# A change to a kernel

A Trainium2 kernel in raw Bass. Each change is traced through the code before it is run; then its result is given, and at the end why.

## The inputs

The reference program's inputs, by name, type and shape:

~~~text
x: float32 [100000, 64]
src: int32 [50000]
dst: int32 [50000]
edge_type_8: int32 [50000]
node_type_4: int32 [100000]
L0_gnn_k_lin: float32 [4, 64, 64]
L0_gnn_q_lin: float32 [4, 64, 64]
L0_gnn_v_lin: float32 [4, 64, 64]
L0_gnn_a_lin: float32 [4, 64, 64]
L0_gnn_rel_att: float32 [8, 64, 64]
L0_gnn_rel_msg: float32 [8, 64, 64]
L0_gnn_rel_pri: float32 [8]
L0_gnn_skip: float32 [4]
L1_gnn_proj_cosim: float32 [64, 64]
L1_gnn_W_ffn: float32 [64, 64]
L1_gnn_b_ffn: float32 [64]
L2_gnn_W0: float32 [64, 128]
L2_gnn_b0: float32 [128]
L2_gnn_W1: float32 [128, 64]
L2_gnn_b1: float32 [64]
L3_gnn_Wq: float32 [64, 64]
L3_gnn_bq: float32 [64]
L3_gnn_Wk: float32 [64, 64]
L3_gnn_bk: float32 [64]
L3_gnn_Wv: float32 [64, 64]
L3_gnn_bv: float32 [64]
L3_gnn_Wo: float32 [64, 64]
L3_gnn_bo: float32 [64]
L3_gnn_Wf: float32 [64, 64]
L3_gnn_bf: float32 [64]
L3_gnn_gamma: float32 [64]
L3_gnn_beta: float32 [64]
~~~

## The kernel

This version passes the check below. Parts that the changes do not touch are left out, as marked.

~~~python
from contextlib import ExitStack
import numpy as np
import concourse.bass as bass
from concourse import mybir
P = 128
D = 64
NODES = 100000
EDGES = 50000
GE = 512
TU = GE // P
U = 3
NG = -(-EDGES // (GE * U)) * U
EP = NG * GE
CH = EP // P
GN = 1024
RN = GN // P
NP = NG * GN
PADN = NODES
TW = 68
FAR = 8388608.0
BIG = 1.7e38
# ... lines 22 to 28 stand in the diff
BF16 = mybir.dt.bfloat16
ALU = mybir.AluOpType
ACT = mybir.ActivationFunctionType
AX = mybir.AxisListType.X
CONST_COLS = [("ident", 128), ("ones", 128), ("heads", 128), ("types", 4), ("rels", 4), ("less_rels", 4), ("eps", 1)]
WEIGHT_COLS = [
    ("q", 256), ("kv", 256), ("att", 256), ("msg", 256), ("pri", 4), ("a", 256), ("skip", 256),
    ("proj", 64), ("ffnT", 64), ("bffn", 1), ("bffn_row", 64),
    ("w0", 128), ("b0", 1), ("w1", 64), ("b1", 1), ("b1_row", 64),
    ("wq", 64), ("bq", 1), ("wk", 64), ("bk", 1), ("wv", 64), ("bv", 1),
# ... lines 39 to 49 left out
class Step:
# ... lines 51 to 54 left out
    def on(self):
        return not isinstance(self.n, int) or 0 <= self.n < NG
    def first(self):
        return isinstance(self.n, int) and self.n == 0
def run_groups(eng, body, u=U, tail=LAST):
    for n in range(NG + tail):
        body(Step(n, n // u, n % u, u))
def wait(eng, sem, value, passed=None):
    if isinstance(value, int) and value <= 0:
        return
    eng.wait_ge(sem, value)
    if passed is not None and not isinstance(value, int):
        eng.sem_inc(passed, 1)
class Chain:
    def __init__(self, eng, sem, step, per):
        self.eng, self.sem, self.base, self.per, self.i = eng, sem, step.n * per, per, 0
    def link(self, ins):
        self.i += 1
        assert self.i <= self.per
        ins.then_inc(self.sem, 1)
        self.eng.wait_ge(self.sem, self.base + self.i)
# ... lines 76 to 83 left out
class Norm:
# ... lines 85 to 120 left out
    def root(self, a, st, eps):
        a.wait_ge(self.summed, st.n + 1)
        a.activation(self.std[:, :], self.ss[:, :], ACT.Sqrt, bias=eps, scale=1.0 / D).then_inc(self.rooted, 1)
# ... lines 124 to 129 left out
class Small:
    def __init__(self, s, name, rows=RN):
# ... lines 132 to 145 left out
    def root(self, a, st, eps):
        a.wait_ge(self.summed, st.n + 1)
        wait(a, self.inverted, st.n)
        a.activation(self.std[:, :], self.ss[:, :], ACT.Sqrt, bias=eps, scale=1.0 / D).then_inc(self.rooted, 1)
# ... lines 150 to 152 left out
class Scope:
# ... lines 154 to 160 left out
    def sb(self, name, shape, dt=F32):
        return self.ctx.enter_context(self.nc.sbuf_tensor(f"{self.tag}_{name}", shape, dt))
    def ps(self, name, shape, dt=F32):
        return self.ctx.enter_context(self.nc.psum_tensor(f"{self.tag}_ps_{name}", shape, dt))
    def sem(self, name):
        self.used.append(self.nc.alloc_semaphore(f"{self.tag}_s_{name}"))
        return self.used[-1]
    def sems(self, name, n=U):
        return [self.sem(f"{name}{i}") for i in range(n)]
    def norm(self, name, rows):
        return Norm(self.sb, self.sem, f"{self.tag}_{name}", rows)
def edge_rows(table, at, width=D):
    return table[bass.ds(at, GE), :].rearrange("(u p) f -> p u f", p=P)
def node_rows(table, at):
    return table[bass.ds(at, GN), :].rearrange("(p j) f -> p j f", j=RN)
def over_parts(row, at, parts):
    return row[bass.ds(at, GE)].partition_broadcast(parts)
class Env:
    pass
def build(nc, x, node_type, src_idx, dst_idx, etype_row, dst_row, chunk_id, edge_id, consts, weights, out):
# ... lines 181 to 185 left out
    e.T0 = dram("t0", [NP, TW])
    e.XD = dram("xd", [EP, TW])
# ... lines 188 to 201 left out
    with ExitStack() as ctx:
        keep = Scope(nc, ctx, "keep")
        e.pe_passed, e.sp_passed, e.pool_passed = [keep.sem(f"{n}_passed") for n in ("pe", "sp", "pool")]
        e.cst = keep.sb("consts", [P, CONST_W])
        e.wts = keep.sb("weights", [P, WEIGHT_W])
        e.C = {n: e.cst[:, a:b] for n, (a, b) in CONST_AT.items()}
        e.W = {n: e.wts[:, a:b] for n, (a, b) in WEIGHT_AT.items()}
        e.relu_b = keep.sb("relu_b", [P, D])
        e.bq8 = keep.sb("bq8", [P, 1])
        e.bfo = keep.sb("bfo", [P, D])
        e.bfo_cent = keep.sb("bfo_cent", [P, D])
        e.bfo_beta = keep.sb("bfo_beta", [P, D])
# ... lines 214 to 219 stand in the diff
        e.scat_ptr = keep.sb("scat_ptr", [P, CH], I32)
        e.scat_out = keep.sb("scat_out", [P, CH], I32)
        e.ptr_pay = keep.sb("ptr_pay", [P, CH, 2])
        e.ptrs = keep.sb("ptrs", [P, CH, 2])
        e.has = keep.sb("has", [P, CH])
        e.gate = keep.sb("gate", [P, CH])
        e.idx1 = keep.sb("idx1", [P, CH], I32)
        e.idxsd = keep.sb("idxsd", [P, CH], I32)
        e.idx2 = keep.sb("idx2", [P, CH], I32)
        e.segc = keep.sb("segc", [P, CH])
        e.segn = keep.sb("segn", [P, CH])
        tables(nc, e, dst_row, chunk_id, edge_id, src_idx, dst_idx, node_type, consts, weights)
        dense(nc, e, NG)
        scores(nc, e)
        softmax(nc, e)
        attend(nc, e)
        difference(nc, e)
        propagate(nc, e)
# ... lines 238 to 244 stand in the diff
        dst = s.sb("dst", [P, CH], I32)
        prv = s.sb("prev", [P, CH], I32)
        nxt = s.sb("next", [P, CH], I32)
        eid = s.sb("eid", [P, CH])
        eid_major = s.sb("eid_major", [P, CH])
# ... lines 250 to 252 left out
        ends = s.sb("ends", [P, P])
        carry = s.sb("carry", [P, 1])
        sig = s.sb("sig", [P, 256])
        row_sum = s.sb("row_sum", [P, 1])
        b1_cent, left, wide, total = [s.sb(n, [P, D]) for n in ("b1_cent", "left", "wide", "total")]
# ... lines 258 to 266 stand in the diff
        loaded, chain, turned, carried, stored, back = [s.sem(n) for n in
# ... lines 268 to 275 stand in the diff
                pool.dma_start(e.gather0[:, :, 0:TU], src_idx).then_inc(idx_in, 16)
                pool.dma_start(e.gather0[:, :, TU:2 * TU], dst_idx).then_inc(idx_in, 16)
                pool.dma_start(eid_major[:, :], edge_id).then_inc(idx_in, 16)
                wait(pool, meta_done, 1, e.pool_passed)
                rows_of = lambda t: t.rearrange("(p j) -> p j", j=CH)
# ... lines 281 to 283 left out
                wait(pool, stored, 48, e.pool_passed)
# ... lines 285 to 289 left out
            def _(sp):
                chunks = lambda off: dst_row[off:off + EP].rearrange("(p j) -> p j", j=CH)
                sp.dma_start(e.wts[:, :], weights).then_inc(weights_in, 16)
                sp.dma_start(dst[:, :], chunks(1)).then_inc(loaded, 16)
                sp.dma_start(prv[:, :], chunks(0)).then_inc(loaded, 16)
# ... lines 295 to 322 stand in the diff
                    ins.then_inc(chain, 1)
                    v.wait_ge(chain, n[0])
                v.wait_ge(loaded, 80)
                link(v.tensor_tensor(e.segc[:, :], dst[:, :], prv[:, :], ALU.is_equal))
                link(v.tensor_tensor(e.segn[:, :], dst[:, :], nxt[:, :], ALU.is_equal))
# ... lines 328 to 342 left out
                for half in range(2):
                    link(v.tensor_copy(e.a_pair[half * D:(half + 1) * D, :, :], a_types[:, :, half, :]))
                    link(v.tensor_copy(e.msg_twice[:, :, half, :], e.W["msg"].rearrange("p (c m) -> p c m", c=4)))
# ... lines 346 to 353 left out
                link(v.tensor_tensor(e.bfo_beta[:, :], e.bfo[:, :], e.W["beta"], ALU.add))
                for to, w in ((e.W["wfx"][:, 0:D], e.W["wfx"][:, 0:D]), (e.W["wob"][:, 0:D], e.W["wob"][:, 0:D]),
                              (e.W["wf2"][:, 0:D], e.W["wf2"][:, 0:D]), (e.W["wf2"][:, P:P + D], e.W["wf2"][:, P:P + D]),
                              (e.bfo_cent[:, :], e.bfo[:, :])):
                    link(v.tensor_reduce(row_sum[:, :], w, AX, ALU.add))
                    link(v.tensor_scalar(row_sum[:, :], row_sum[:, :], 1.0 / D, None, ALU.mult))
                    link(v.tensor_scalar(to, w, row_sum[:, 0:1], None, ALU.subtract))
                link(v.tensor_copy(e.w1_pair[:, 0, :], e.W["w1"]))
                link(v.tensor_reduce(row_sum[:, :], e.W["w1"], AX, ALU.add))
                link(v.tensor_scalar(row_sum[:, :], row_sum[:, :], 1.0 / D, None, ALU.mult))
                link(v.tensor_scalar(e.w1_pair[:, 1, :], e.W["w1"], row_sum[:, 0:1], None, ALU.subtract))
                link(v.tensor_reduce(row_sum[:, :], e.W["b1_row"], AX, ALU.add))
# ... lines 366 to 373 stand in the diff
                        link(v.tensor_copy(piece[:, :], left[:, :]))
                        link(v.tensor_copy(wide[:, :], piece[:, :]))
                        link(v.tensor_tensor(left[:, :], left[:, :], wide[:, :], ALU.subtract))
# ... lines 377 to 392 stand in the diff
                v.tensor_copy(e.ptr_pay[:, :, 0], eid_major[:, :])
                v.tensor_copy(e.ptr_pay[:, :, 1], ps_major[2][:, :])
                link(v.tensor_copy(dstf[:, :, :], e.gather0[:, :, TU:2 * TU]))
                v.scalar_tensor_tensor(out=by_group(e.scat_out[:, :]), in0=by_group(ps_major[0][:, :]), scalar=FAR,
                                       in1=dstf[:, :, :], op0=ALU.mult, op1=ALU.add)
                link(v.tensor_scalar(by_group(tmp[:, :]), dstf[:, :, :], TW / 2.0, TW / 2.0 - 1.0, ALU.mult, ALU.add))
# ... lines 399 to 413 left out
class Dense:
    PARTS = 4
    ON_V = 4
    def __init__(self, s, e, first, count):
        self.s, self.e, self.first, self.count = s, e, first, count
        slots = lambda name, n=U: [s.sb(f"d{name}_{i}", [P, RN, D]) for i in range(n)]
        one = lambda name: s.sb(f"d{name}", [P, RN, D])
        self.xin, self.x2, self.c2, self.h2, self.x3, self.h3, self.x4 = [
# ... lines 422 to 427 left out
        self.ps_hid = [s.ps(f"dhid{half}", [P, GE]) for half in range(2)]
        self.ps_m, self.ps_h = s.ps("dm", [P, RN, 2, D]), s.ps("dh", [P, RN, 2, D])
        self.n2, self.n3, self.n4 = Small(s, "dn2"), Small(s, "dn3"), Small(s, "dn4")
        self.x_in, self.h2_out, self.h3_out, self.x4_out = [s.sems(n) for n in ("dxi", "dh2o", "dh3o", "dx4o")]
# ... lines 432 to 437 left out
        self.rows = lambda b: b.unsqueeze(1).broadcast_to([P, RN, D])
    def on(self, b):
        return 0 <= b.n < self.count
    def at(self, b):
        return (self.first + b.n) * GN
    def steps(self):
        return self.count + 4
    def sync(self, sp, st):
        if self.on(st):
            wait(sp, self.x2_done, st.n - (U - 1), self.e.sp_passed)
            sp.dma_start(self.xin[st.s][:, :, :], node_rows(self.e.x, self.at(st))).then_inc(self.x_in[st.s], 16)
        b = st.back(2)
        if self.on(b):
            wait(sp, self.h2_done, b.n + 1, self.e.sp_passed)
            sp.dma_start(node_rows(self.e.U2, self.at(b) + EP), self.h2[b.s][:, :, :]).then_inc(self.h2_out[b.s], 16)
        b = st.back(4)
        if self.on(b):
            wait(sp, self.h3_done, b.n + 1, self.e.sp_passed)
            wait(sp, self.h3_rows, b.n + 1, self.e.sp_passed)
            sp.dma_start(node_rows(self.e.U3, self.at(b) + EP), self.h3[b.s][:, :, :]).then_inc(self.h3_out[b.s], 16)
        b = st.back(6)
        if self.on(b):
            wait(sp, self.x4_done, b.n + 1, self.e.sp_passed)
            sp.dma_start(node_rows(self.e.out, self.at(b)), self.x4[b.s][:, :, :]).then_inc(self.x4_out[b.s], 16)
    def sync_end(self, sp):
        for sems in (self.h2_out, self.h3_out, self.x4_out):
            for i in range(U):
                wait(sp, sems[i], 16 * len(range(i, self.count, U)), self.e.sp_passed)
    def vector(self, v, st, part):
        e, d, f, f1, g = self.e, st, st.back(2), st.back(3), st.back(4)
        n2, n3, n4 = self.n2, self.n3, self.n4
        if part == 0:
            if self.on(f1):
                n3.recip(v, f1)
            if self.on(d):
                v.wait_ge(self.x_in[d.s], 16 * (d.k + 1))
                wait(v, self.x3_done, d.n - (U - 1))
                v.tensor_tensor(self.x2[d.s][:, :, :], self.xin[d.s][:, :, :], self.rows(e.relu_b[:, :]), ALU.add).then_inc(self.x2_done, 1)
            if self.on(f1):
                k = RN - self.ON_V
                v.wait_ge(n3.inverted, f1.n + 1)
                wait(v, self.h3_out[f1.s], 16 * f1.k)
                v.scalar_tensor_tensor(out=self.h3[f1.s][:, k:RN, :], in0=self.c3[f1.n % 2][:, k:RN, :], scalar=0.0,
                                       in1=n3.rstd[:, k:RN].unsqueeze(2).broadcast_to([P, RN - k, D]),
# ... lines 482 to 526 left out
    def scalar(self, a, st, part):
# ... lines 528 to 535 left out
        if part == 0:
# ... lines 537 to 540 left out
            if self.on(f1):
                scale_rows(self.n3, self.c3[f1.n % 2], self.h3, f1, self.h3_out, self.h3_done, RN - self.ON_V)
# ... lines 543 to 552 left out
        if part == 2:
# ... lines 554 to 556 left out
            if self.on(d1):
                for half in range(2):
                    a.wait_ge(self.hid_ready, 2 * d1.n + half + 1)
                    a.activation(self.hid[:, half, :], self.ps_hid[half][:, :], ACT.Relu, bias=e.W["b0"]).then_inc(self.hid_kept, 1)
            if self.on(d):
                self.n2.root(a, d, eps)
        if part == 3:
            if self.on(d):
                scale_rows(self.n2, self.c2[d.s], self.h2, d, self.h2_out, self.h2_done, RN)
            if self.on(f):
                self.n3.root(a, f, eps)
    def tensor(self, pe, st, part):
# ... lines 569 to 575 left out
        if part == 0:
            if self.on(m2):
# ... lines 578 to 580 left out
                for j in range(RN):
                    a, c = j % 2, j // 2
                    if j % 4 == 0:
                        pe.matmul(self.ps_m[:, j:j + 4, :, :], e.ones3[:, :], e.bias_m[:, :, :, :], start=True, stop=False,
# ... lines 585 to 598 left out
        if part == 2:
            if self.on(d):
                wait(pe, self.t2_kept, d.n + 1, passed)
                for half in range(2):
                    wait(pe, self.hid_kept, 2 * (d.n - 1) + half + 1, passed)
                    pe.matmul(self.ps_hid[half][:, :], e.W["w0"][64 * half:64 * half + 64, :],
                              self.h2t[64 * half:64 * half + 64, :], start=True, stop=True).then_inc(self.hid_ready, 1)
            if self.on(f):
# ... lines 607 to 609 left out
                for bank in range(2):
                    pe.matmul(self.ps_h[:, 4 * bank:4 * bank + 4, :, :], e.ones3[:, :], e.bias_h[:, :, :, :],
# ... lines 612 to 618 left out
def dense(nc, e, count):
    with ExitStack() as ctx:
        s = Scope(nc, ctx, "den")
        den = Dense(s, e, 0, count)
        ptr_out = s.sem("ptr_out")
        XU = 6
# ... lines 625 to 631 stand in the diff
        with nc.Block() as block:
# ... lines 633 to 638 stand in the diff
                                            oob_is_err=False).then_inc(ptr_out, 16)
                wait(pool, ptr_out, 16 * CH, e.pool_passed)
                for k, b in enumerate(early):
                    i = k % XU
                    wait(pool, xd_out[i], 16 * (k // XU), e.pool_passed)
                    for u in range(TU):
                        pool.indirect_dma_start(xd[i][:, u, :], None, e.T0,
                                                bass.IndirectOffsetOnAxis(ap=e.gather0[:, b, TU + u:TU + u + 1], axis=0),
                                                bounds_check=NP - 1, oob_is_err=False).then_inc(gathered[i], 16)
            @block.sync
# ... lines 649 to 654 stand in the diff
                        sp.dma_start(edge_rows(e.XD, early[k] * GE, TW), xd[i][:, :, :]).then_inc(xd_out[i], 16)
                den.sync_end(sp)
                for i in range(XU):
                    wait(sp, xd_out[i], 16 * len(range(i, len(early), XU)), e.sp_passed)
            @block.vector
# ... lines 660 to 673 left out
def scores(nc, e):
    with ExitStack() as ctx:
# ... lines 676 to 678 left out
        xg = [s.sb(f"xg{i}", [P, R, TW]) for i in range(U)]
# ... lines 680 to 683 left out
        et = [s.sb(f"et{i}", [P, GE], I32) for i in range(U)]
# ... lines 685 to 693 left out
        gathered, et_in, h_out, xd_in, v_out = [s.sems(n) for n in ("g", "et", "ho", "xd", "vo")]
        dst_in, xd_out = s.sems("di"), s.sems("xdo")
# ... lines 696 to 702 left out
        with nc.Block() as block:
            @block.gpsimd
            def _(pool):
                def body(st):
                    b = st
                    i = b.s
                    wait(pool, h_done, b.n - (U - 1), e.pool_passed)
                    wait(pool, ptr_c, b.n - (U - 1), e.pool_passed)
                    for u in range(TU):
                        pool.indirect_dma_start(xg[i][:, u, :], None, e.T0,
                                                bass.IndirectOffsetOnAxis(ap=e.gather0[:, b.n, u:u + 1], axis=0),
                                                bounds_check=NP - 1, oob_is_err=False).then_inc(gathered[i], 16)
                    if b.n in LATE:
                        wait(pool, type_kept, b.n - (U - 1), e.pool_passed)
                        wait(pool, xd_out[i], 16 * (late_of(b.n) - 1), e.pool_passed)
                        for u in range(TU):
                            pool.indirect_dma_start(xg[i][:, TU + u, :], None, e.T0,
                                                    bass.IndirectOffsetOnAxis(ap=e.gather0[:, b.n, TU + u:TU + u + 1], axis=0),
                                                    bounds_check=NP - 1, oob_is_err=False).then_inc(dst_in[i], 16)
                run_groups(pool, body, U, 0)
            @block.sync
            def _(sp):
                def body(st):
                    if st.on():
                        wait(sp, q_used, st.n - (U - 1), e.sp_passed)
                        sp.dma_start(et[st.s][:, :], over_parts(e.etype_row, st.n * GE, P)).then_inc(et_in[st.s], 16)
                        if st.n not in LATE:
                            wait(sp, h_done, st.n - (U - 1), e.sp_passed)
                            wait(sp, type_kept, st.n - (U - 1), e.sp_passed)
                            wait(sp, xd_out[st.s], 16 * late_of(st.n), e.sp_passed)
                            sp.dma_start(xg[st.s][:, TU:R, :], edge_rows(e.XD, st.n * GE, TW)).then_inc(xd_in[st.s], 16)
                    b = st.back(1)
                    if b.on() and b.n in LATE:
                        wait(sp, dst_in[b.s], 16 * TU * late_of(b.n), e.sp_passed)
                        sp.dma_start(edge_rows(e.XD, b.n * GE, TW), xg[b.s][:, TU:R, :]).then_inc(xd_out[b.s], 16)
                    if b.on():
                        wait(sp, h_done, b.n + 1, e.sp_passed)
                        sp.dma_start(edge_rows(e.U1, b.n * GE + EP), hid[b.s][:, 0:TU, :]).then_inc(h_out[b.s], 16)
                    b = st.back(3)
                    if b.on():
                        wait(sp, kv_kept, b.n + 1, e.sp_passed)
                        sp.dma_start(e.VT[:, bass.ds(b.n * GE, GE)], kv[b.s][D:P, :]).then_inc(v_out[b.s], 16)
                run_groups(sp, body, U, 3)
                for b in range(NB):
                    n = min(P, CH - b * P)
                    wait(sp, rows_kept, 2 * b + 2, e.sp_passed)
                    for to, rows in ((e.logit, lrows), (e.dtype_row, trows)):
                        sp.dma_start(to[b * P * P:(b * P + n) * P].rearrange("(r p) -> r p", p=P), rows[0:n, b, :]).then_inc(l_out, 16)
                wait(sp, l_out, 32 * NB, e.sp_passed)
                for sems in (h_out, v_out):
                    for i in range(U):
                        wait(sp, sems[i], 16 * (NG // U), e.sp_passed)
                for i in range(U):
                    wait(sp, xd_out[i], 16 * late_of(NG - U + i), e.sp_passed)
            @block.vector
            def _(v):
                def body(st):
# ... lines 760 to 788 left out
                    if st.on():
                        nrm.sumsq(v, st)
                        v.tensor_copy(e.ptrs[:, bass.ds(st.n * TU, TU), :], xg[st.s][:, 0:TU, TW - 2:TW]).then_inc(ptr_c, 1)
                        wait(v, hx_done, st.n)
                        c.put(v.tensor_tensor(onehot[:, :, :], e.C["types"].unsqueeze(1).broadcast_to([P, R, 4]),
# ... lines 794 to 806 left out
                run_groups(v, body, U, 3)
            @block.scalar
            def _(a):
                def body(st):
                    d, b, g = st.back(1), st.back(2), st.back(4)
                    def keep(side):
# ... lines 813 to 819 left out
                    if d.on():
                        keep(0)
                    if st.on():
                        nrm.square(a, st)
                        a.copy(tmajor[:, bass.ds(st.n * TU, TU)], xg[st.s][:, TU:R, D]).then_inc(type_kept, 1)
                    if d.on():
                        keep(1)
                    if g.on():
                        a.wait_ge(l_ready, g.n + 1)
                        a.copy(lmajor[:, bass.ds(g.n * TU, TU)], ps_l[:, :]).then_inc(l_kept, 1)
                    if st.on():
                        nrm.root(a, st, e.C["eps"])
                run_groups(a, body, U, 4)
# ... lines 833 to 838 left out
            def _(pe):
# ... lines 840 to 876 left out
                run_groups(pe, body, U, 4)
                wait(pe, l_kept, NG)
                wait(pe, type_kept, NG)
# ... lines 880 to 884 left out
def softmax(nc, e):
    with ExitStack() as ctx:
# ... lines 887 to 897 left out
        local, turned, row_done, back, alpha_done = [s.sem(n) for n in ("local", "turned", "row", "back", "alpha")]
        max_done = s.sem("maxd")
        with nc.Block() as block:
            @block.sync
            def _(sp):
                sp.dma_start(lg[:, :], e.logit.rearrange("(p j) -> p j", j=CH)).then_inc(loaded, 16)
                wait(sp, alpha_done, 1, e.sp_passed)
                sp.dma_start(e.alpha.rearrange("(p j) -> p j", j=CH), a1[:, :]).then_inc(stored, 16)
                wait(sp, stored, 16, e.sp_passed)
# ... lines 907 to 914 left out
            def _(pe):
                for i in range(4):
# ... lines 917 to 923 left out
                    row = carried[0:1, 0:P] if i % 2 == 0 else carried[0:1, 1:P + 1]
                    pe.matmul(ps_c[:, :], row, e.C["ones"][0:1, 0:1], start=True, stop=True).then_inc(back, 1)
# ... lines 926 to 928 left out
                def link(ins):
                    n[0] += 1
                    ins.then_inc(chain, 1)
                    v.wait_ge(chain, n[0])
# ... lines 933 to 990 left out
def attend(nc, e):
    with ExitStack() as ctx:
# ... lines 993 to 1007 left out
        v_in, et_in, al_in, same_in, dty_in, xd_in, h_out, xh_out = [
            s.sems(n) for n in ("v", "et", "al", "sa", "dt", "xd", "ho", "xho")]
        vx_done, m_ready, am_done, agg_done, aggx_done, y_ready, x1_kept, h_done, turned, kept = [
            s.sem(n) for n in ("vx", "mr", "am", "ag", "agx", "yr", "x1", "h", "tu", "kept")]
        with nc.Block() as block:
            @block.sync
            def _(sp):
                def body(st):
                    i, at = st.s, st.n * GE
                    if st.on():
                        wait(sp, vx_done, st.n - (U - 1), e.sp_passed)
                        for half in range(2):
                            sp.dma_start(vin[i][half * D:(half + 1) * D, :], e.VT[:, bass.ds(at, GE)]).then_inc(v_in[i], 16)
                        sp.dma_start(et[i][:, :], over_parts(e.etype_row, at, P)).then_inc(et_in[i], 16)
                    b = st.back(1)
                    if b.on():
                        wait(sp, aggx_done, b.n - (U - 1), e.sp_passed)
                        sp.dma_start(al[b.s][:, :], over_parts(e.alpha, b.n * GE, P)).then_inc(al_in[b.s], 16)
                        sp.dma_start(same[b.s][:, :], over_parts(e.same_prev, b.n * GE, P)).then_inc(same_in[b.s], 16)
                        sp.dma_start(dty[b.s][:, :], over_parts(e.dtype_row, b.n * GE, P)).then_inc(dty_in[b.s], 16)
                        wait(sp, y_ready, b.n - (U - 1), e.sp_passed)
                        sp.dma_start(xd[b.s][:, :, :], edge_rows(e.XD, b.n * GE, TW)).then_inc(xd_in[b.s], 16)
# ... lines 1030 to 1083 left out
            def _(a):
                def body(st):
# ... lines 1086 to 1099 left out
                    if t.on():
                        a.wait_ge(kept, t.n + 1)
                        a.dma_start(e.XH1[:, bass.ds(t.n * GE, GE)], xh[t.s][:, :]).then_inc(xh_out[t.s], 16)
# ... lines 1103 to 1111 left out
                for sems in (h_out, xh_out):
                    for i in range(U):
                        a.wait_ge(sems[i], 16 * (NG // U))
# ... lines 1115 to 1143 left out
def gather(pool, table, idx_all, gat, gathered, st, pos, rows, rest=None, rested=None):
# ... lines 1145 to 1153 left out
def difference(nc, e):
    with ExitStack() as ctx:
# ... lines 1156 to 1174 left out
        gathered, hd_in, same_in, sd_out = [s.sems(n) for n in ("g", "hd", "sa", "so")]
# ... lines 1176 to 1179 left out
        cleared, fin, tot_done, n_ready, gate_done, rooted, clip_done = [
            s.sem(n) for n in ("clr", "fin", "td", "nr", "gd", "rt", "cl")]
        pos = lambda st: st.n * -1 + (NG - 1)
        with nc.Block() as block:
            @block.gpsimd
            def _(pool):
                def body(st):
                    wait(pool, turned, st.n - (U - 1), e.pool_passed)
                    wait(pool, sq1, st.n - (U - 1), e.pool_passed)
                    gather(pool, e.U1, e.idx1, hs, gathered, st, pos(st), 2 * EP)
                run_groups(pool, body, U, 0)
            @block.sync
            def _(sp):
                def body(st):
                    if st.on():
                        i, at = st.s, pos(st) * GE
                        wait(sp, sd_done, st.n - (U - 1), e.sp_passed)
                        sp.dma_start(hd[i][:, :], e.XH1[0:D, bass.ds(at, GE)]).then_inc(hd_in[i], 16)
                        sp.dma_start(same[i][:, :], over_parts(e.same_next, at, D)).then_inc(same_in[i], 16)
                    b = st.back(4)
                    if b.on():
                        wait(sp, b_kept, b.n + 1, e.sp_passed)
                        sp.dma_start(edge_rows(e.SD, pos(b) * GE), sdr[b.s][:, :, :]).then_inc(sd_out[b.s], 16)
                run_groups(sp, body, U, 4)
                for i in range(U):
                    wait(sp, sd_out[i], 16 * (NG // U), e.sp_passed)
            @block.vector
            def _(v):
                v.memset(nacc[D:P, :, :], 0.0).then_inc(cleared, 1)
# ... lines 1209 to 1239 left out
                def link(ins):
                    n[0] += 1
                    ins.then_inc(fin, 1)
                    v.wait_ge(fin, n[0])
                v.wait_ge(sq1, NG)
                v.wait_ge(sq2, NG)
# ... lines 1246 to 1250 left out
                v.wait_ge(c_kept, NG)
# ... lines 1252 to 1256 left out
            def _(a):
                def body(st):
# ... lines 1259 to 1262 left out
                    if st.on():
                        a.wait_ge(gathered[st.s], 16 * TU * (st.k + 1))
                        wait(a, sq1, st.n)
                        a.activation(junk_s[:, :, :], hs[st.s][:, :, :], ACT.Square,
                                     accum_out=nacc[:, 0, bass.ds(st.n, 1)]).then_inc(sq1, 1)
# ... lines 1268 to 1271 left out
                    if st.on():
                        a.wait_ge(hb_done, st.n + 1)
                        wait(a, sq2, st.n)
                        a.activation(junk_d[:, :], hb[st.s][:, :], ACT.Square,
                                     accum_out=nacc[0:D, 1, bass.ds(st.n, 1)]).then_inc(sq2, 1)
                    if b.on():
                        a.wait_ge(c_ready, b.n + 1)
                        a.copy(e.gate[:, bass.ds(pos(b) * TU, TU)], ps_c[:, :]).then_inc(c_kept, 1)
                a.wait_ge(cleared, 1)
# ... lines 1281 to 1315 left out
def propagate(nc, e):
    with ExitStack() as ctx:
# ... lines 1318 to 1331 left out
        gathered, same_in, x1_in, x2_out, h2_out = [s.sems(n) for n in ("g", "sa", "x1", "x2", "h2")]
        gm_done, turned, agg_done, f_ready, relu_done, x2_done, x_ready, h_done = [
            s.sem(n) for n in ("gm", "tu", "ag", "fr", "rd", "xd", "xr", "hd")]
        with nc.Block() as block:
            @block.gpsimd
            def _(pool):
                def body(st):
                    wait(pool, gm_done, st.n - (U - 1), e.pool_passed)
                    gather(pool, e.SD, e.idxsd, gat, gathered, st, st.n, EP, rest, rested)
                run_groups(pool, body, U, 0)
            @block.sync
            def _(sp):
                def body(st):
                    b = st.back(1)
                    if b.on():
                        wait(sp, agg_done, b.n - (U - 1), e.sp_passed)
                        sp.dma_start(same[b.s][:, :], over_parts(e.same_prev, b.n * GE, D)).then_inc(same_in[b.s], 16)
                    b = st.back(3)
                    if b.on():
                        wait(sp, x2_done, b.n - (U - 1), e.sp_passed)
                        sp.dma_start(x1[b.s][:, :], e.XH1[D:P, bass.ds(b.n * GE, GE)]).then_inc(x1_in[b.s], 16)
                    b = st.back(5)
                    if b.on():
                        wait(sp, x2_done, b.n + 1, e.sp_passed)
                        sp.dma_start(e.X2T[:, bass.ds(b.n * GE, GE)], x2[b.s][:, :]).then_inc(x2_out[b.s], 16)
                run_groups(sp, body, U, 5)
                for i in range(U):
                    wait(sp, x2_out[i], 16 * (NG // U), e.sp_passed)
# ... lines 1360 to 1401 left out
            def _(a):
                def body(st):
                    b, g = st.back(3), st.back(6)
                    if g.on():
                        nrm.square(a, g)
                        nrm.root(a, g, e.C["eps"])
                    if b.on():
                        a.wait_ge(f_ready, b.n + 1)
                        wait(a, x2_done, b.n - (U - 1))
                        a.activation(ffn[b.s][:, :], ps_f[:, :], ACT.Relu, bias=e.W["bffn"][0:D, :]).then_inc(relu_done, 1)
                    if g.on():
                        a.wait_ge(h_done, g.n + 1)
                        a.dma_start(edge_rows(e.U2, g.n * GE), h2[g.s][:, :, :]).then_inc(h2_out[g.s], 16)
                run_groups(a, body, U, 6)
                for i in range(U):
                    a.wait_ge(h2_out[i], 16 * (NG // U))
            @block.tensor
            def _(pe):
                def body(st):
                    d, f, x = st.back(1), st.back(3), st.back(5)
                    if d.on():
                        i = d.s
                        wait(pe, gm_done, d.n + 1, e.pe_passed)
                        wait(pe, agg_done, d.n - (U - 1), e.pe_passed)
                        for u in range(TU):
                            m = pe.transpose(ps_t[i][:, u * P:(u + 1) * P], gm[i][:, u, :], e.C["ident"])
                        m.then_inc(turned, 1)
                    if f.on():
                        wait(pe, agg_done, f.n + 1, e.pe_passed)
                        wait(pe, relu_done, f.n, e.pe_passed)
                        pe.matmul(ps_f[:, :], e.W["ffnT"][0:D, :], agg[f.s][:, :], start=True, stop=True).then_inc(f_ready, 1)
                    if x.on():
                        wait(pe, x2_done, x.n + 1, e.pe_passed)
                        wait(pe, nrm.centered, x.n - (U - 1), e.pe_passed)
                        for u in range(TU):
                            m = pe.transpose(ps_x[x.s][:, u, :], x2[x.s][:, u * P:(u + 1) * P], e.C["ident"][0:D, 0:D])
                        m.then_inc(x_ready, 1)
                run_groups(pe, body, U, 5)
def mlp(nc, e):
    with ExitStack() as ctx:
# ... lines 1442 to 1459 left out
        gathered, own_in, same_in, x2_in, h_out, xh_out = [s.sems(n) for n in ("g", "own", "sa", "x2", "ho", "xo")]
# ... lines 1461 to 1463 left out
        with nc.Block() as block:
            @block.gpsimd
            def _(pool):
                def body(st):
                    wait(pool, t_ready, st.n - (U - 1), e.pool_passed)
                    gather(pool, e.U2, e.idx2, gat, gathered, st, st.n, EP + NP, rest, rested)
                run_groups(pool, body, U, 0)
            @block.sync
            def _(sp):
                def body(st):
                    if st.on():
                        i, at = st.s, st.n * GE
                        wait(sp, o_ready, st.n - (U - 1), e.sp_passed)
                        sp.dma_start(own[i][:, :, :], edge_rows(e.U2, at)).then_inc(own_in[i], 16)
                        wait(sp, agg_done, st.n - (U - 1), e.sp_passed)
                        sp.dma_start(same[i][:, :], over_parts(e.same_prev, at, D)).then_inc(same_in[i], 16)
                    b = st.back(2)
                    if b.on():
                        wait(sp, x3_done, b.n - (U - 1), e.sp_passed)
                        sp.dma_start(x2[b.s][:, :], e.X2T[:, bass.ds(b.n * GE, GE)]).then_inc(x2_in[b.s], 16)
# ... lines 1484 to 1528 left out
            def _(a):
                def body(st):
                    d, g, t = st.back(2), st.back(5), st.back(6)
                    if t.on():
                        a.dma_start(edge_rows(e.U3, t.n * GE), hx[t.s][:, :, 0:D]).then_inc(h_out[t.s], 16)
                    if d.on():
                        a.wait_ge(h1_ready, d.n + 1)
                        a.activation(hid[:, :], ps_1[:, :], ACT.Relu, bias=e.W["b0"]).then_inc(hid_done, 1)
                    if t.on():
                        a.wait_ge(hx_turned, t.n + 1)
                        wait(a, xh_out[t.s], 16 * t.k)
                        a.copy(xh[t.s][:, :], ps_h[:, :]).then_inc(kept, 1)
                    if g.on():
                        nrm.square(a, g)
                    if t.on():
                        a.wait_ge(kept, t.n + 1)
                        a.dma_start(e.XH3[:, bass.ds(t.n * GE, GE)], xh[t.s][:, :]).then_inc(xh_out[t.s], 16)
                    if g.on():
                        nrm.root(a, g, e.C["eps"])
                    if g.on():
                        a.wait_ge(h_done, g.n + 1)
                run_groups(a, body, U, 6)
                for sems in (h_out, xh_out):
                    for i in range(U):
                        a.wait_ge(sems[i], 16 * (NG // U))
# ... lines 1554 to 1591 left out
def heads(nc, e):
    with ExitStack() as ctx:
# ... lines 1594 to 1615 left out
        gathered, xl_in, same_in, x4_out = [s.sems(n) for n in ("g", "xl", "sa", "xo")]
# ... lines 1617 to 1621 left out
        with nc.Block() as block:
            @block.gpsimd
            def _(pool):
                def body(st):
                    if st.on():
                        wait(pool, turned, st.n - (U - 1), e.pool_passed)
                        gather(pool, e.U3, e.idx2, gat, gathered, st, pos(st), EP + NP)
                    b = st.back(5)
                    if b.on():
                        i = b.s
                        wait(pool, x4_done, b.n + 1, e.pool_passed)
                        for u in range(TU):
                            c = pos(b) * TU + u
                            pool.indirect_dma_start(e.out, bass.IndirectOffsetOnAxis(ap=e.scat_out[:, c:c + 1], axis=0),
                                                    x4[i][:, u, :], None, bounds_check=NP - 1,
                                                    oob_is_err=False).then_inc(x4_out[i], 16)
                run_groups(pool, body, U, 5)
                for i in range(U):
                    wait(pool, x4_out[i], 16 * TU * (NG // U), e.pool_passed)
            @block.sync
            def _(sp):
                def body(st):
                    if st.on():
                        i, at = st.s, pos(st) * GE
                        wait(sp, xb_done, st.n - (U - 1), e.sp_passed)
                        sp.dma_start(xl[i][:, :], e.XH3[:, bass.ds(at, GE)]).then_inc(xl_in[i], 16)
                        wait(sp, wv_done, st.n - (U - 1), e.sp_passed)
                        sp.dma_start(same[i][:, :], over_parts(e.same_next, at, P)).then_inc(same_in[i], 16)
# ... lines 1650 to 1717 left out
            def _(a):
                a.preload_act_table_set("natural_log_exp_and_others")
                def body(st):
# ... lines 1721 to 1729 left out
                    if c.on():
                        a.wait_ge(wv_done, c.n + 1)
                        a.activation(lnz[D:P, :], wv[c.s][D:P, :], ACT.Ln, bias=e.C["ones"][D:P, 0:1]).then_inc(lnz_done, 1)
                    if g.on():
                        a.wait_ge(nrm.summed, g.n + 1)
                        a.activation(nrm.std[:, :], nrm.ss[:, :], ACT.Ln, bias=e.C["eps"], scale=1.0 / D).then_inc(lnc, 1)
# ... lines 1736 to 1742 left out
                    if st.on():
                        a.wait_ge(q_ready, st.n + 1)
                        wait(a, prod_done, st.n - (U - 1))
                        a.activation(qt[st.s][:, :], ps_q[:, :], ACT.Identity, bias=e.bq8[0:D, :], scale=1.0 / 8.0).then_inc(q_kept, 1)
# ... lines 1747 to 1750 left out
                    if st.on():
                        a.wait_ge(v_ready, st.n + 1)
                        wait(a, wz_done, st.n - (U - 1))
                        a.activation(vt[st.s][:, :], ps_v[:, :], ACT.Identity, bias=e.W["bv"][0:D, :]).then_inc(v_kept, 1)
# ... lines 1755 to 1798 left out
    put("types", np.tile(np.arange(4, dtype=np.float32), (P, 1)))
# ... lines 1800 to 1805 left out
    def put(name, a, row=0, col=0):
# ... lines 1807 to 1813 left out
    for half in range(2):
# ... lines 1815 to 1827 left out
    for half in range(2):
# ... lines 1829 to 1834 left out
    put("b1_row", np.tile(np.asarray(i["L2_gnn_b1"])[None], (P, 1)))
# ... lines 1836 to 1841 left out
    for half in range(2):
# ... lines 1843 to 1880 left out
~~~

## The check

Each version is built for the chip and then run in the instruction-level simulator with its race detector on. The run must end, and the outputs must be finite and agree with the reference within bounds. A version can fail by a data race, a semaphore race, a deadlock, NaN or inf, wrong values, a read of memory that it has not written, or a refusal by the build. The simulator fills memory that was never written with NaN and refuses most reads of bytes that still belong to an earlier tile. The race detector takes semaphore waits and drains, with what follows from them, as order. Queue order serves between TensorE's matmuls and transposes, except in the row-tile case below; on another engine it does not order a compute instruction's write after an earlier compute instruction's read, whatever the distance. It also counts as data races, when nothing orders them, two engines on one PSUM bank and 32-partition quadrant, reads included; two matmuls from different row tiles of one tiling mode into one bank and quadrant; and two Pool instructions in which different Q7 cores both read or both write the same 16 partitions, the cores being counted from each operand's start partition. A wait on an engine's compute instruction covers its earlier compute instructions. Most reads of SBUF or PSUM bytes last written under another tensor's name are refused, padding included.

## Change 1, to the kernel above

~~~diff
--- before.py
+++ after.py
@@ -22,7 +22,7 @@
 EPS = 1e-5
 LAST = 2
 REST = 128
-EARLY = 56
+EARLY = 26
 LATE = [b for b in range(NG) if b * (NG - EARLY) // NG != (b + 1) * (NG - EARLY) // NG]
 F32 = mybir.dt.float32
 I32 = mybir.dt.int32
@@ -214,6 +214,7 @@
         e.a_pair = keep.sb("a_pair", [P, 2, D])
         e.msg_twice = keep.sb("msg_twice", [P, 4, 2, D])
         e.bias_h, e.bias_m = keep.sb("bias_h", [P, TU, 2, D], BF16), keep.sb("bias_m", [P, TU, 2, D], BF16)
+        e.ntypes = keep.sb("types", [P, NG * RN], I32)
         e.ones3 = keep.sb("ones3", [P, P], BF16)
         e.w1_pair = keep.sb("w1_pair", [P, 2, D])
         e.gather0 = keep.sb("gather0", [P, NG, 2 * TU], I32)
@@ -238,7 +239,6 @@
         mlp(nc, e)
         heads(nc, e)
 def tables(nc, e, dst_row, chunk_id, edge_id, src_idx, dst_idx, node_type, consts, weights):
-    UT = 9
     NB = -(-CH // P)
     with ExitStack() as ctx:
         s = Scope(nc, ctx, "tab")
@@ -258,9 +258,6 @@
         piece = s.sb("piece", [P, D], BF16)
         blocks = s.sb("blocks", [P, 3, NB, P])
         dstf = s.sb("dstf", [P, NG, TU])
-        types = s.sb("types", [P, NG * RN], I32)
-        row = [s.sb(f"row{i}", [P, RN, TW]) for i in range(UT)]
-        xin = [s.sb(f"x{i}", [P, RN, D]) for i in range(UT)]
         pt = s.ps("pt", [P, P])
         pc = s.ps("pc", [P, 1])
         ps_major = [s.ps(f"major{i}", [P, CH]) for i in range(3)]
@@ -268,8 +265,7 @@
                                                         ("loaded", "chain", "turned", "carried", "stored", "back")]
         sig_e, weights_in, row_done, meta_done = s.sem("sig_e"), s.sem("weights_in"), s.sem("row_done"), s.sem("meta_done")
         local_done, idx_in, majored = s.sem("local_done"), s.sem("idx_in"), s.sem("majored")
-        x_in, copied, typed, row_out = s.sems("x_in", UT), s.sem("copied"), s.sem("typed"), s.sems("row_out", UT)
-        types_in, cleared = s.sem("types_in"), s.sem("cleared")
+        types_in = s.sem("types_in")
         with nc.Block() as block:
             @block.gpsimd
             def _(pool):
@@ -295,28 +291,14 @@
                 sp.dma_start(nxt[:, :], chunks(2)).then_inc(loaded, 16)
                 sp.dma_start(eid[:, :], chunk_id).then_inc(loaded, 16)
                 sp.dma_start(e.cst[:, :], consts).then_inc(loaded, 16)
-                sp.dma_start(types[:, :], node_type).then_inc(types_in, 16)
-                def body(st):
-                    if st.on():
-                        wait(sp, copied, st.n - (UT - 1), e.sp_passed)
-                        sp.dma_start(xin[st.s][:, :, :], node_rows(e.x, st.n * GN)).then_inc(x_in[st.s], 16)
-                run_groups(sp, body, UT, 0)
+                sp.dma_start(e.ntypes[:, :], node_type).then_inc(types_in, 16)
+                wait(sp, types_in, 16, e.sp_passed)
             @block.scalar
             def _(act):
                 act.wait_ge(weights_in, 16)
                 act.activation(sig[0:D, :], e.W["skip"][0:D, :], ACT.Sigmoid).then_inc(sig_e, 1)
-                def body(st):
-                    if st.on():
-                        act.wait_ge(copied, st.n + 1)
-                        act.wait_ge(typed, st.n + 1)
-                        act.dma_start(node_rows(e.T0, st.n * GN), row[st.s][:, :, :]).then_inc(row_out[st.s], 16)
-                run_groups(act, body, UT, 0)
-                for i in range(UT):
-                    act.wait_ge(row_out[i], 16 * (NG // UT))
             @block.vector
             def _(v):
-                for i in range(UT):
-                    v.memset(row[i][:, :, :], 0.0).then_inc(cleared, 1)
                 n = [0]
                 def link(ins):
                     n[0] += 1
@@ -366,8 +348,7 @@
                 link(v.tensor_scalar(row_sum[:, :], row_sum[:, :], 1.0 / D, None, ALU.mult))
                 link(v.tensor_scalar(b1_cent[:, :], e.W["b1_row"], row_sum[:, 0:1], None, ALU.subtract))
                 link(v.memset(e.ones3[:, :], 1.0))
-                for to, half, bias in ((e.bias_h, 0, e.bfo_cent[:, :]), (e.bias_h, 1, e.bfo_beta[:, :]),
-                                       (e.bias_m, 0, e.W["b1_row"]), (e.bias_m, 1, b1_cent[:, :])):
+                def exact_thirds(to, half, bias):
                     link(v.tensor_copy(left[:, :], bias))
                     link(v.memset(total[:, :], 0.0))
                     for third in range(3):
@@ -377,16 +358,10 @@
                         link(v.scalar_tensor_tensor(out=total[:, :], in0=wide[:, :], scalar=e.C["ident"][:, third:third + 1],
                                                     in1=total[:, :], op0=ALU.mult, op1=ALU.add))
                     link(v.tensor_copy(to[:, :, half, :], total[:, :].unsqueeze(1).broadcast_to([P, TU, D])))
-                link(v.tensor_scalar(e.bq8[:, :], e.W["bq"], 1.0 / 8.0, None, ALU.mult))
-                v.wait_ge(cleared, UT)
-                v.wait_ge(types_in, 16)
-                def body(st):
-                    if st.on():
-                        v.wait_ge(x_in[st.s], 16 * (st.k + 1))
-                        wait(v, row_out[st.s], 16 * st.k)
-                        v.tensor_copy(row[st.s][:, :, 0:D], xin[st.s][:, :, :]).then_inc(copied, 1)
-                        v.tensor_copy(row[st.s][:, :, D], types[:, bass.ds(st.n * RN, RN)]).then_inc(typed, 1)
-                run_groups(v, body, UT, 0)
+                exact_thirds(e.bias_h, 0, e.bfo_cent[:, :])
+                exact_thirds(e.bias_h, 1, e.bfo_beta[:, :])
+                exact_thirds(e.bias_m, 0, e.W["b1_row"])
+                exact_thirds(e.bias_m, 1, b1_cent[:, :])
                 by_group = lambda t: t.rearrange("p (g u) -> p g u", u=TU)
                 v.wait_ge(idx_in, 48)
                 v.wait_ge(majored, 1)
@@ -625,7 +600,12 @@
         early = [b for b in range(NG) if b not in LATE]
         xd = [s.sb(f"xd{i}", [P, TU, TW]) for i in range(XU)]
         gathered, xd_out = s.sems("g", XU), s.sems("xdo", XU)
-        head = count * 66 // 99
+        UT = 14
+        row = [s.sb(f"row{i}", [P, RN, TW]) for i in range(UT)]
+        row_in, row_out, cleared, typed = s.sems("ri", UT), s.sems("ro", UT), s.sem("clr"), s.sem("typed")
+        def rows_at(n):
+            return range(0, UT) if n == 0 else range(min(NG, UT + 7 * (n - 1)), min(NG, UT + 7 * n))
+        head = count * 83 // 99
         def stored_at(n):
             m, of = n - head, count - head
             return range(len(early) * m // of, len(early) * (m + 1) // of) if 0 <= m < of else range(0)
@@ -633,6 +613,17 @@
             @block.gpsimd
             def _(pool):
                 pairs = e.T0.rearrange("n (a b) -> (n a) b", b=2)
+                for i in range(UT):
+                    pool.memset(row[i][:, :, D:TW], 0.0).then_inc(cleared, 1)
+                wait(pool, cleared, UT, e.pool_passed)
+                for n in range(NG):
+                    i = n % UT
+                    wait(pool, row_in[i], 16 * (n // UT + 1), e.pool_passed)
+                    pool.tensor_copy(row[i][:, :, D], e.ntypes[:, n * RN:(n + 1) * RN]).then_inc(typed, 1)
+                    wait(pool, typed, n + 1, e.pool_passed)
+                    pool.dma_start(node_rows(e.T0, n * GN), row[i][:, :, :]).then_inc(row_out[i], 16)
+                for i in range(UT):
+                    wait(pool, row_out[i], 16 * len(range(i, NG, UT)), e.pool_passed)
                 for c in range(CH):
                     pool.indirect_dma_start(pairs, bass.IndirectOffsetOnAxis(ap=e.scat_ptr[:, c:c + 1], axis=0),
                                             e.ptr_pay[:, c, :], None, bounds_check=NP * TW // 2 - 1,
@@ -649,6 +640,9 @@
             def _(sp):
                 for n in range(count + 6):
                     den.sync(sp, den.step(n))
+                    for r in rows_at(n):
+                        wait(sp, row_out[r % UT], 16 * (r // UT), e.sp_passed)
+                        sp.dma_start(row[r % UT][:, :, 0:D], node_rows(e.x, r * GN)).then_inc(row_in[r % UT], 16)
                     for k in stored_at(n):
                         i = k % XU
                         wait(sp, gathered[i], 16 * TU * (k // XU + 1), e.sp_passed)
~~~

### Trace

1. Hunks in order.
   - `EARLY` goes from 56 to 26, so `LATE` changes.
   - `e.ntypes`, I32 [P, NG*RN], joins the keep scope.
   - `UT = 9` is removed from `tables`.
   - `types`, `row`, `xin` leave `tables`.
   - Semaphores `x_in`, `copied`, `typed`, `row_out`, `cleared` leave `tables`; `types_in` stays.
   - The sync engine loads `e.ntypes` and waits on `types_in`; its x loads, the scalar stores to T0 and the vector memsets go.
   - The bias loop becomes `exact_thirds`, called four times.
   - The line that writes `e.bq8` and the vector row-copy loop are removed.
   - `dense` gets 14 `row` buffers, `row_in`, `row_out`, `cleared`, `typed`, `rows_at`, and a new `head`.
   - Pool in `dense` builds the T0 rows before the pointer scatter.
   - Sync in `dense` loads x into the rows.

2. Constants. GE*U is 1536, and 50000/1536 rounds up to 33, so NG = 99, CH = 396, NP = 101376. `LATE` takes b where floor(73b/99) steps: 73 groups, leaving 26 in `early`. `head = 99*83//99 = 83`, `of` = 16. At n = 83 `stored_at` gives range(0, 1), at n = 98 range(24, 26): all 26 are stored once, in order. XU = 6, and Pool gathers slot k after `16 * (k // XU)` of `xd_out`, which Sync supplies in the same order. `late_of` is left out, but it is called with a group number throughout; the printed waits on `xd_out` and `dst_in` have no literal 56 or 43. Nothing printed here breaks with the new split.

3. Does `rows_at` cover each row once? n = 0 gives 0..13; n = 1 gives range(14, 21); n = 2 gives 21..27; n = 12 gives 91..97; n = 13 gives range(98, 99); n = 14 gives range(99, 99), empty. All 99 rows are loaded, and 14 exceeds neither the loop of 105 nor the slots. Closed.

4. Can Sync and Pool wait on each other? Row 0's load waits on value 0, so it issues at once. Pool waits `row_in[0]` at 16, copies, waits `typed` at 1, stores, and `row_out[0]` reaches 16. Row 14 on Sync waits `row_out[0]` at 16*1, which depends only on row 0. Row 50 is slot 8, with load wait 48 and Pool wait 64: the loads so far on slot 8 are rows 8, 22, 36, 50, which is 64. Row 98 is slot 0, with load wait 112 and Pool wait 128. Pool's tail wait on slot 0 is 16*len(0, 14, ..., 98) = 128. Pool needs only these loads until it reaches the scatter, and `den.sync` waits on semaphores named for the dense engines, not on Pool's row work. No cycle appears.

5. Races on `row`. The memset writes `[:, :, D:TW]` while the load writes `[:, :, 0:D]`: columns 64..67 against 0..63, disjoint. The copy to column 64 follows `wait(pool, cleared, UT, ...)`, so the memset is complete. The store reads all 68 columns after `row_in` and `typed` waits. On reuse, is the copy for row 14 ordered after the store of row 0 has read slot 0? Sync waits `row_out[0]` >= 16, then issues the load whose completion Pool waits on at 32; the chain orders it. Two increments of one slot's semaphore are likewise never outstanding together: each load follows the previous store's completion, which itself followed Pool's wait. Every Pool operand starts at partition 0, so the cores keep to their own 16 partitions. Closed.

6. Operand legality. `pool.tensor_copy(row[i][:, :, D], e.ntypes[:, n * RN:(n + 1) * RN])` is [128, 8] to [128, 8], both in SBUF; the Trainium skill bars GpSimd from PSUM only and lists `tensor_copy` among its operations. The conversion from I32 to F32 is in an engine copy, and both row DMAs are F32 to F32 if x is F32, as the removed load into `xin` shows. `e.ntypes` is written by a DMA in `tables`, and Sync now waits `types_in` at 16 before it leaves that block, so the bytes have landed before `dense`.

7. T0 readers. The scatter into `pairs` follows Pool's 14 final `row_out` waits, so the whole of T0 has landed before pointers overwrite columns 66 and 67. Gathers follow `ptr_out` at 16*CH. Removing the scalar-engine stores from `tables` therefore leaves no printed reader early.

8. Space. `row` costs 14*8*68*4 = 30464 bytes and `ntypes` 99*8*4 = 3168 bytes per partition. `Dense` allocations are partly left out, so the total cannot be formed. Twenty-eight DMA semaphores plus two are added to `dense`; its total is not formed either.

9. Bias hunk. `exact_thirds` keeps its body and is called for (bias_h, 0), (bias_h, 1), (bias_m, 0), (bias_m, 1) with the same four sources. The helper tiles are still chained by `link`. The next removed line is not part of any row work:
   `link(v.tensor_scalar(e.bq8[:, :], e.W["bq"], 1.0 / 8.0, None, ALU.mult))`.
   Is it added back anywhere? The diff's added lines name `bq8` nowhere: not in `tables`, not in the new `dense` code.

10. Is `e.bq8` still read? `e.bq8 = keep.sb("bq8", [P, 1])` remains, and `heads` runs `a.activation(qt[st.s][:, :], ps_q[:, :], ACT.Identity, bias=e.bq8[0:D, :], scale=1.0 / 8.0)` for every group. The first trip reads 64 partitions of a tensor in the keep scope, whose bytes no later scope shares. A second writer could stand only in an unchanged left-out line; the printed lines hold none, and the removed one already wrote all 128 partitions with the finished value. So the bias is memory that was never written. If it were let through, the simulator's NaN would enter `qt` through scale * in + bias.

11. Other removals. The waits on `cleared`, `types_in` and `row_out` in `tables` go with the row loop they served. The vector queue continues at `v.wait_ge(idx_in, 48)` with `n` and `chain` counted by `link`, so one link fewer shifts the count consistently.

12. Weighing. The row pipeline closes on counts, order and operands. The lost write of `e.bq8` is certain on every schedule and is met at the first query activation in `heads`. The source of the fault is a read of never-written SBUF. The forecast is a failure by that read, with NaN as the nearest alternative label.

Verdict before the run: it reads memory that it has not written, or goes out of bounds (chance of passing: 4 in 100).

### Result

The version read memory that it had not written, or went out of bounds.

~~~text
RuntimeError: Attempt to read data for sbuf tensor keep_bq8 (id: 9) accessed memory that's uninitialized
~~~

## Trying a fix

Steps 9 and 10 found this fault: the message names `keep_bq8`, the tensor `bq8` of the `keep` scope, as uninitialized. A repair has to write `e.bq8` once in `tables`; after the last `exact_thirds` call, where the removed line stood, `link` orders it.

~~~diff
--- before.py
+++ after.py
@@ -363,4 +363,5 @@
                 exact_thirds(e.bias_m, 0, e.W["b1_row"])
                 exact_thirds(e.bias_m, 1, b1_cent[:, :])
+                link(v.tensor_scalar(e.bq8[:, :], e.W["bq"], 1.0 / 8.0, None, ALU.mult))
                 by_group = lambda t: t.rearrange("p (g u) -> p g u", u=TU)
                 v.wait_ge(idx_in, 48)
~~~

The restored line writes all 128 partitions of `e.bq8` in `tables`, so the activation in `heads` finds bq/8 as before. `link` counts one more increment and its wait together. The run reached `heads` before it stopped, so the row pipeline and the space in `dense` have already held. What remains is a fault that shows only later in `heads` or in the comparison of outputs, such as a wrong value; that is a small risk. Chance of passing: 93 in 100.

The patched version passed the check.

The run confirms the patch, though not on a chip: `e.bq8` is written again, which cures the fault and gives up no part of the change. The forecast's "The run reached `heads` before it stopped" is an inference: the message names a tensor, no instruction, and the only printed reader stands in `heads`. That the row pipeline and the space hold is shown by the pass.

## Why change 1 failed

The deciding rule comes from the check: most reads of memory that was never written are refused, and this read of a bias operand is one of them. Before the change, the deleted `link` line in `tables` protected the reader by writing all 128 partitions. An allocation writes nothing.

A chip would be harmed too. The Trainium skill says ScalarE adds the bias operand to every scaled element, and here that operand would be leftover bytes, so the queries would likely be wrong with no error to show it.

The trace in hindsight. Steps 9 and 10 decided the case and hold. Step 10 allowed for a second writer in "an unchanged left-out line", and the message shows that none had written the bytes read. Step 2 rested on the left-out body of `late_of`, and step 8 could not form a space total; the patched version keeps the new split, the 14 row buffers and the 30 added semaphores, and its pass settles both for the check. No second fault showed.

To carry over. When a change deletes or moves a block of setup code, list every tensor that each deleted line wrote, the lines merely adjacent to the block included, and for each one that is still read, find a remaining writer that writes the bytes before the read.
